# A change to a kernel

A Trainium2 kernel in raw Bass. Each change is traced through the code before it is run; then its result is given, and at the end why.

## The inputs

The reference program's inputs, by name, type and shape:

~~~text
x: float32 [32, 128, 1024]
ctx_4096: float32 [32, 128, 1024]
L0_xattn_Wq: float32 [128, 128]
L0_xattn_bq: float32 [128]
L0_xattn_Wk: float32 [128, 128]
L0_xattn_bk: float32 [128]
L0_xattn_Wv: float32 [128, 128]
L0_xattn_bv: float32 [128]
L0_xattn_Wo: float32 [128, 128]
L0_xattn_bo: float32 [128]
L0_xattn_gn_w: float32 [128]
L0_xattn_gn_b: float32 [128]
L1_xattn_Wq: float32 [1024, 1024]
L1_xattn_Aq: float32 [1024, 16]
L1_xattn_Bq: float32 [16, 1024]
L1_xattn_Wk: float32 [1024, 256]
L1_xattn_Ak: float32 [1024, 16]
L1_xattn_Bk: float32 [16, 256]
L1_xattn_Wv: float32 [1024, 256]
L1_xattn_Av: float32 [1024, 16]
L1_xattn_Bv: float32 [16, 256]
L1_xattn_Wo: float32 [1024, 1024]
L1_xattn_Ao: float32 [1024, 16]
L1_xattn_Bo: float32 [16, 1024]
~~~

## The kernel

This version passes the check below. Parts that the changes do not touch are left out, as marked.

~~~python
from contextlib import ExitStack
import concourse.bass as bass
from concourse import mybir
F32 = mybir.dt.float32
F32R = mybir.dt.float32r
BF16 = mybir.dt.bfloat16
ALU = mybir.AluOpType
ACT = mybir.ActivationFunctionType
AX_X = mybir.AxisListType.X
P = 128
BANK = 512
DMA = 16
def xattn_two_layers(nc, x, ctx_4096, ctx_turned, first_layer, wkv_in, w_units, factors_kv, factors_q, factors_o, out):
    B, E, L = x.shape
    HID = L
    KV = wkv_in.shape[2] // 2
    NC = HID // P
    HALF = HID // 2
    H0, D0 = 8, E // 8
    NH, HD = 32, HID // 32
    NKV = KV // HD
    GROUP = NH // NKV
    GQ = P // HD
    NQ = NKV // GQ
    HEADS = GQ * GROUP
    RING = 3
    HALVES = B * NQ
    GB = 4
    NG = B // GB
    PAIRS = B // 2
    PRODUCTS = 7
# ... lines 32 to 37 left out
    with ExitStack() as ctx:
# ... lines 39 to 115 left out
        BOTH_ROWS, THIRD_ROWS = slice(0, 2 * HD), slice(2 * HD, 3 * HD)
        PIECE = 2 * GROUP * BANK * 4
        at[0] = shared
        hT_place = at[0]
        hT = [sb(f"hT{i}", [P, 2, 2, NC, 2 * P], F32R) for i in range(2)]
        q_place = at[0]
        q_part = [sb(f"q_part{i}", [P, 2, GB, 2, P], F32R) for i in range(2)]
        q_stack = [sb(f"q_stack{i}", [3 * HD + 2, GQ, GROUP, P], F32R) for i in range(RING)]
# ... lines 124 to 126 left out
        c_sb = sb("c_sb", [P, 4, BANK])
        op = {0: sb("op0", [P, 2, GROUP, P], F32R)}
        last_place = at[0]
        op[1] = sb("op1", [P, 2, GROUP, P], F32R)
        maxes = sb("maxes", [P, GB * GB * NQ, GQ, GROUP])
        sums = sb("sums", [P, GB * GB * NQ, GQ, GROUP])
# ... lines 133 to 142 left out
        def tile_at(name, place, dtype=F32):
            at[0] = place
            return sb(name, [P, GROUP, BANK], dtype)
        w_blk = [tile_at(f"w_blk{i}", block_place[i]) for i in range(4)]
        w_sum = {m: tile_at(f"w_sum{m}", place) for m, place in sum_place.items()}
# ... lines 148 to 150 left out
        wo = [[tile_at(f"wo{m}_{part}", place[m], F32R) for part, place in enumerate((hi_place, lo_place))]
              for m in range(PRODUCTS)]
        at[0] = hT_place + PIECE
        for m in range(2, 6):
            op[m] = sb(f"op{m}", [P, 2, GROUP, P], F32R)
        assert at[0] == hT_place + 2 * PIECE
        at[0] = q_place
        s2_sb = sb("s2_sb", [P, BANK])
        h_blk = [sb(f"h_blk{i}", [P, BANK]) for i in range(2)]
        lse_rows = sb("lse_rows", [P, 1, 2, P])
        at[0] = q_place + 4 * 2 * GB * 2 * P
        op[6] = sb("op6", [P, 2, GROUP, P], F32R)
        h_blk += [sb(f"h_blk{i}", [P, BANK]) for i in (2, 3)]
        banks = [ctx.enter_context(nc.psum_tensor(f"bank{i}", [P, 2 * BANK], F32)) for i in range(4)]
        def bank(i):
            return banks[i // 2][:, i % 2 * BANK:(i % 2 + 1) * BANK]
# ... lines 167 to 169 left out
        S = {n: ctx.enter_context(nc.semaphore(n)) for n in (
# ... lines 171 to 175 left out
            "yT_hi", "yT_lo", "ysum", "gram_mm", "gram_m", "gram_h", "gram_turn", "gram", "t1_mm", "t1", "sbq",
            "s_mm", "s_sb", "s_max", "s_neg", "s_exp", "s_rec", "att", "n1_mm", "n1", "mix_mm",
            "mix", "mix_hi", "mix_lo", "xbias", "x_hi", "x_lo", "mx_mm", "bn", "agg", "st",
            "st1_mm", "dev", "nm", "st2", "st2_mm", "ve", "pow", "gsc", "gbi", "h", "kv_mm",
            "kv", "kv_keys", "kT_mm", "kT_hi", "kT", "h_out0", "h_out1", "kv_out0", "kv_out1", "stack_ones",
            "h_in0", "h_in1", "hT_mm", "hT_hi", "hT_lo", "q_mm", "q_hi", "q_lo", "q_out0", "q_out1",
# ... lines 182 to 188 stand in the diff
            "ident_zero", "mask_zero", "ident", "above", "mask", "half", "avg", "stats"))}
        units = [("kv", c, 0) for c in range(NC)]
        units += [("q", c, half) for c in range(NC) for half in range(2)]
        units += [("o", *of) for c in range(GROUP) for of in ((c, 0), (c, 1), (c + GROUP, 1), (c + GROUP, 0))]
        N_UNITS = len(units)
        FIRST_Q, FIRST_O = NC, NC + 2 * NC
# ... lines 195 to 197 left out
        POOL_LOWER = tuple(n for n in range(NC) if n not in LOWER)
        FACTOR_ROWS, A_LOWER, B_LOWER = slice(0, 3 * HD), slice(HD, 2 * HD), slice(2 * HD, 3 * HD)
# ... lines 200 to 207 left out
        def prep_parts(n):
# ... lines 209 to 212 left out
            hi, lo = (wq[:, half * GROUP:(half + 1) * GROUP, part, c, :].rearrange(
                "p j (g d) -> p g j d", g=GQ) for part in range(2))
            return raw.rearrange("p (g j d) -> p g j d", g=GQ, j=GROUP), hi, lo
# ... lines 216 to 227 left out
        small = {key: bank(6 + i % 2) for i, (key, _, _) in enumerate(small_uses)}
        small_freed = {key: small_uses[i - 2][1:] for i, (key, _, _) in enumerate(small_uses) if i >= 2}
        for n in range(NC):
            small["prep", n] = bank((4, 5, 0, 1)[n % 4])
            if n >= 4:
                small_freed["prep", n] = ("prep_merged", n - 3)
        for b in range(B - 1):
            small["kT", b] = bank(3)[:, 2 * P:4 * P]
# ... lines 236 to 239 left out
        QUERY_SLOTS = 4 * NC * NG
        STEP = 16
        END = QUERY_SLOTS + STEP * PAIRS
        PRODUCT_SLOTS = {i: (m, part) for m, both in enumerate(((0, 1), (2, 3), (4, 5), (7, 8), (9, 10), (11, 12), (13, 15)))
                         for part, i in enumerate(both)}
        AHEAD = 19
        FIRST_SCORES, LAST_TURN, LAST_EARLY = 24, QUERY_SLOTS - 4 * NC, QUERY_SLOTS - AHEAD - 5
        def step_of(w):
            return divmod(w - QUERY_SLOTS, STEP)
        LOG_GROUPS = ((0, 1, 2, 3), (4, 5), (6,), (7,))
        SCORE_UNITS = HALVES * GROUP
        score_slot, score_at, log_slot, log_steps = {}, {}, {}, set()
        rest = 0
        for w in range(FIRST_SCORES, END):
            n = len(score_slot)
            pair, i = step_of(w)
            chunk = len(log_slot)
            if chunk < len(LOG_GROUPS) and n >= GB * NQ * GROUP * (LOG_GROUPS[chunk][-1] + 1):
# ... lines 258 to 260 left out
                elif i == 0:
                    log_slot[chunk] = w + 7
                    log_steps.add(pair)
            if n == SCORE_UNITS or w < rest:
# ... lines 265 to 267 left out
            elif w < QUERY_SLOTS:
# ... lines 269 to 274 left out
        assert log_slot[1] < QUERY_SLOTS - AHEAD and len(score_slot) == SCORE_UNITS and len(log_slot) == len(LOG_GROUPS)
        log_at = {w: chunk for chunk, w in log_slot.items()}
        LOG_ADD, LOG_TURN, LOG_ROWS, LOG_OUT = 2, 5, 6, 7
        def log_chunk(w, after):
            return log_at.get(w - after)
        def again_slot(n):
            w = QUERY_SLOTS - AHEAD + n
            pair, i = step_of(w)
            return w if pair not in log_steps or not 5 <= i < 9 else w - i + (5, 5, 6, 6)[i - 5]
        again_at = {}
        for n in range(HALVES * GQ):
            again_at.setdefault(again_slot(n), []).append(n)
        values_at = {QUERY_SLOTS - AHEAD + GQ * (k - 2) + (7 if k >= 2 else 4 + k): k for k in range(HALVES)}
        context_at = {QUERY_SLOTS - AHEAD + GQ * k + 5: k for k in range(HALVES)}
        turn_at = {i - 4: i for i in range(4, 8)}
        turn_at |= {11 + 2 * i: 8 + i for i in range(8)}
        turn_at |= {4 * NC * (g - 1) + 4 * i + 1: 8 * g + i for g in range(2, NG) for i in range(8)}
# ... lines 292 to 295 left out
        for i in range(2 * B):
            turn_freed[i] = last_in.get(turn_bank(i), -1) + 1
# ... lines 298 to 302 left out
        def score_bank(n):
            return bank(5 + n % 3 if score_slot[n] < LAST_EARLY else 6 + n % 2)
        EARLY_SCORES = sum(w < LAST_EARLY for w in score_slot.values())
        score_freed = {}
        last_in = {}
        for n in range(SCORE_UNITS):
            where = 5 + n % 3 if n < EARLY_SCORES else 6 + n % 2
            score_freed[n] = last_in.get(where, -1) + 1
            last_in[where] = n
# ... lines 312 to 323 stand in the diff
        for n in range(SCORE_UNITS):
            score_place[n] = n % 8 if score_slot[n - n % 2] < FIRST_STACK_LAST else n % GROUP
            place_freed[n] = last_in.get(score_place[n], -1) + 1
            last_in[score_place[n]] = n
        TWO_STACKS = sum(score_slot[n - n % 2] < FIRST_STACK_LAST for n in score_slot)
        def place_in(n):
# ... lines 330 to 332 left out
        def queries_out(k):
            b, q = divmod(k, NQ)
            return (NC * (b // GB) + GROUP * q + GROUP) // 2 - 1
        WO_LOADS = {QUERY_SLOTS + w: i for i, w in enumerate((-31, -28, -23, -18))}
        WO_UPPER = {}
        for m, halves in enumerate(((-24, -23), (-11, -10), (-7, -6), (-3, -2), (0, 1), (4, 5), (8, 9))):
            for half, w in enumerate(halves):
                WO_UPPER.setdefault(QUERY_SLOTS + w, []).append((m, half))
        WO_LOWER = {}
        for m, halves in enumerate(((-18, -17), (-8, -7), (-4, -3), (-2, -1), (6, 7), (8, 9), (10, 11))):
            for half, w in enumerate(halves):
# ... lines 344 to 346 left out
        for n in range(0, SCORE_UNITS, 2):
# ... lines 348 to 354 left out
        for n in range(0, HALVES * GQ, 2):
            if n >= 2 * GQ:
                w = again_slot(n + 1 - 2 * GQ) + 1
            elif n >= GQ:
# ... lines 359 to 363 left out
        for k in range(HALVES):
# ... lines 365 to 369 left out
        def log_columns(chunk):
            first = LOG_GROUPS[chunk][0] % GB * GB * NQ
            return slice(first, first + GB * NQ * len(LOG_GROUPS[chunk]))
        def hT_tile(i):
            b, half = divmod(i, 2)
            return [hT[(b // GB + 1) % 2][:, b % GB // 2, part, GROUP * half:GROUP * (half + 1), b % 2 * P:(b % 2 + 1) * P]
                    for part in range(2)]
        def turned(i):
            return bank(turn_bank(i)).rearrange("p (c n) -> p c n", c=GROUP)
        def op_part(m, part):
            return op[m][:, part, :, :].rearrange("p j n -> p (j n)")
        def yT_chunks(half):
            return slice(0, NC) if half is None else slice(4 * half, 4 * half + 4)
        def tensor_program(pe):
# ... lines 384 to 466 left out
            def mixed_x(b):
                if b == 0:
                    pe.wait_ge(S["prep_merged"], NC)
                if b >= 2:
                    pe.wait_ge(S["h"], b - 1)
                if b == B - 1:
                    pe.wait_ge(S["hT_lo"], 3)
                pe.wait_ge(S["mix_hi"], b + 1)
                for part, xs in ((0, x_hi), (0, x_lo), (1, x_hi)):
                    if part:
                        pe.wait_ge(S["mix_lo"], b + 1)
                    elif xs is x_hi:
# ... lines 479 to 481 left out
                    for half in range(2):
                        of = slice(half * BANK, (half + 1) * BANK)
# ... lines 484 to 486 left out
            def turn_h(i):
                b, half = divmod(i, 2)
                if turn_freed[i]:
                    pe.wait_ge(S["hT_lo"], turn_freed[i])
                elif turn_bank(i) == 3:
# ... lines 492 to 494 left out
                elif turn_bank(i) > 3:
                    pe.wait_ge(S["h"], B - 2)
                elif turn_bank(i) == 2:
                    pe.wait_ge(S["kv"], B)
                pe.wait_ge(S[f"h_in{b % 2}"], DMA * (b // 2 + 1))
                for c in range(GROUP):
                    m = pe.transpose(bank(turn_bank(i))[:, c * P:(c + 1) * P],
                                     h_in[b % 2][:, (GROUP * half + c) * P:(GROUP * half + c + 1) * P], ident[:])
                m.then_inc(S["hT_mm"], 1)
            def project_first(w):
                both, quarter = divmod(w, 4)
                if w == 0:
                    pe.wait_ge(S["prep_lo"], 2 * NC)
                    pe.wait_ge(S["h"], B - 1)
                if quarter < 2:
                    pe.wait_ge(S["hT_lo"], 4 * both + 3 + quarter)
                u = quarter // 2
                for c in range(quarter % 2 * GROUP, quarter % 2 * GROUP + GROUP):
                    for part, of in ((0, 0), (1, 0), (0, 1)):
                        m = pe.matmul(bank(u)[:, 2 * both * P:2 * (both + 1) * P], wq[:, u, part, c, :], hT[1][:, both, of, c, :],
                                      start=c == 0 and part == 0 and of == 0, stop=c == NC - 1 and of == 1)
                if both and quarter % 2:
                    m.then_inc(S["q_mm"], 1)
            def project_q(w):
                u, quarter = divmod(w, 4)
                group, block = divmod(u, NC)
                if quarter == 0:
                    pe.wait_ge(S["hT_lo"], 8 * (group + 1))
                    pe.wait_ge(S["q_lo"], u - 1)
                for c in (2 * quarter, 2 * quarter + 1):
                    for part, of in ((0, 0), (1, 0), (0, 1)):
                        m = pe.matmul(bank(u % 2).rearrange("p (a n) -> p a n", a=2), wq[:, block, part, c, :],
                                      hT[(group + 1) % 2][:, :, of, c, :],
                                      start=c == 0 and part == 0 and of == 0, stop=c == NC - 1 and of == 1)
                if quarter == 3:
                    m.then_inc(S["q_mm"], 1)
            def project_o(pair, m, part):
                done = READS * pair
                if part == 0:
# ... lines 534 to 576 stand in the diff
                    mm.then_inc(S["o_mm"], 1)
            def scores(n):
                k, g = divmod(n, GQ)
                place = score_place[n]
                if n == 0:
                    pe.wait_ge(S["h"], B)
# ... lines 583 to 586 left out
                if n % 2 == 0:
                    pe.wait_ge(S[f"score_in{place // 2}"], place_in(n))
                if score_freed[n]:
                    pe.wait_ge(S["exp"], GQ * score_freed[n])
                for j in range(GROUP):
                    m = pe.matmul(score_bank(n)[:, j * P:(j + 1) * P], q_stack[place // GQ][SCORE_ROWS, g, j, :],
                                  k_stack[SCORE_ROWS, k % 2, g, :], start=True, stop=True)
                m.then_inc(S["sc_mm"], 1)
            def turn_log(chunk):
                before = sum(len(groups) for groups in LOG_GROUPS[:chunk])
                columns = log_columns(chunk)
# ... lines 598 to 600 left out
                elif chunk:
                    pe.wait_ge(S["lse_lo"], chunk)
                else:
                    pe.wait_ge(S["hT_lo"], turn_freed[8])
                for i in range(len(LOG_GROUPS[chunk])):
                    first = columns.start + i * GB * NQ
                    m = pe.transpose(bank(3)[:, i * P:(i + 1) * P],
                                     maxes[:, first:first + GB * NQ, :, :].rearrange("p h g j -> p (h g j)"), ident[:])
                m.then_inc(S["lse_mm"], 1)
            def scores_again(n):
# ... lines 611 to 613 left out
                if n < 2:
                    pe.wait_ge(S["exp"], GQ * EARLY_SCORES)
                else:
                    pe.wait_ge(S["st_exp"], n - 1)
# ... lines 618 to 621 left out
                pe.matmul(again_bank(n), k_stack[STACK_ROWS, 2 + k % 2, g, :],
                          again_stack(k)[STACK_ROWS, g, :, :].rearrange("p j n -> p (j n)"),
                          start=True, stop=True).then_inc(S["st_mm"], 1)
            def context(k, w):
# ... lines 626 to 629 left out
                pe.wait_ge(S["st_exp"], GQ * (k + 1))
                for g in range(GQ):
                    m = pe.matmul(bank(3)[g * HD:(g + 1) * HD, :], v_in[:, k % 2, g, :],
                                  probT[:, (GQ * k + g) % PROBS, :], start=True, stop=True)
                m.then_inc(S["pv_mm"], 1)
            def keep_on(n):
                for _ in range(n):
                    pe.transpose(bank(3)[:, 3 * P:4 * P], ident[:], ident[:])
# ... lines 638 to 716 left out
        def scalar_program(act):
            def round_factor(m, second, half=None):
# ... lines 719 to 723 left out
                act.copy(lora[m][FACTOR_ROWS, of], lora_raw[m][FACTOR_ROWS, of]).then_inc(
                    S["lora_b_hi" if second else "lora_a_hi"], 1)
            def round_yT(b, half=None):
# ... lines 727 to 733 left out
                act.copy(yT[b % 2][:, of, 0, :], yT_in[b % 2][:, of, :]).then_inc(S["yT_hi"], 1)
            def prep_round(n):
# ... lines 736 to 742 left out
                act.copy(hi, raw).then_inc(S["prep_hi"], 1)
            def out_hi(m, half):
                of = slice(2 * half, 2 * half + 2)
                if half == 0:
# ... lines 747 to 750 left out
                    act.wait_ge(S["q_mm"], NC * (NG - 1) + (1, 5, 6, 7, 8, 8, 8)[m])
                act.copy(wo[m][0][:, of, :], wo_raw[m][:, of, :]).then_inc(S["wo_hi"], 1)
            def begin_gram(b):
# ... lines 754 to 757 left out
                act.copy(gram_mixed[:], bank(3)[:, P:2 * P]).then_inc(S["gram_m"], 1)
            def split_x(b):
# ... lines 760 to 762 left out
                act.copy(x_hi[:], x_in[b % 2][:]).then_inc(S["x_hi"], 1)
# ... lines 764 to 778 left out
            def round_mix(b):
                act.wait_ge(S["mix"], b + 1)
                act.copy(mix_split[:, 0, :], mix[:]).then_inc(S["mix_hi"], 1)
# ... lines 782 to 785 left out
            def evacuate_n1(b):
# ... lines 787 to 789 left out
                act.copy(n1[:], small["n1", b][:, 0:P]).then_inc(S["n1"], 1)
# ... lines 791 to 796 left out
            def evacuate_kv(b):
# ... lines 798 to 800 left out
                act.copy(kv_sb[b % 2][:, 0:KV].rearrange("p (q d g) -> p q d g", q=NQ, d=HD),
                         bank(2)[:, 0:KV].rearrange("p (q g d) -> p q d g", q=NQ, g=GQ)).then_inc(S["kv_keys"], 1)
                act.copy(kv_sb[b % 2][:, KV:2 * KV], bank(2)[:, KV:2 * KV]).then_inc(S["kv"], 1)
            def evacuate_kT(b):
# ... lines 805 to 807 left out
                act.copy(kT_sb[b % 2][:, :, 0, :], small["kT", b][:, 0:KV].rearrange("p (q t) -> p q t", q=NQ)).then_inc(S["kT_hi"], 1)
            def round_hT(i):
# ... lines 810 to 812 left out
                act.copy(hT_tile(i)[0], turned(i)).then_inc(S["hT_hi"], 1)
            def exponents(n):
# ... lines 815 to 820 left out
                for j in range(GROUP):
                    part = score_bank(n)[:, j * P:(j + 1) * P]
                    act.activation(part, part, ACT.Exp, bias=negs[:, n % RING, j:j + 1], scale=SCORE1,
                                   accum_out=sums[:, score_column(k), g, j:j + 1]).then_inc(S["exp"], 1)
            def logarithms(chunk):
                part = sums[:, log_columns(chunk), :, :].rearrange("p h g j -> p (h g j)")
                act.wait_ge(S["exp"], GQ * GROUP * GB * NQ * (LOG_GROUPS[chunk][-1] + 1))
                act.activation(part, part, ACT.Ln).then_inc(S["ln"], 1)
            def probabilities(n):
# ... lines 830 to 833 left out
                if n >= PROBS:
                    act.wait_ge(S["pv_mm"], (n - PROBS) // GQ + 1)
                act.wait_ge(S["st_mm"], n + 1)
                act.activation(probT[:, n % PROBS, :], again_bank(n), ACT.Exp, scale=SCORE1).then_inc(S["st_exp"], 1)
            def evacuate_context(k):
                if k == 0:
                    act.wait_ge(S["hT_mm"], 2 * B)
# ... lines 841 to 854 stand in the diff
                round_yT(0, half)
            round_factor("kv", False, 1)
            prep_round(0)
            begin_gram(0)
            prep_round(1)
            sum_y(0)
            prep_round(2)
            scale_bias(0)
            for n in range(3, NC):
# ... lines 864 to 902 left out
            round_hT(3)
            write_h(B - 2)
            evacuate_kT(B - 1)
            for w in range(END + 1):
                for n in again_at.get(w - 1, ()):
# ... lines 908 to 916 stand in the diff
                    write_h(B - 1)
                for part in WO_UPPER.get(w, ()):
                    out_hi(*part)
                if w in log_at:
                    logarithms(log_at[w])
                if w in score_at:
                    exponents(score_at[w])
        def vector_program(dve):
            def lower_part(m, rows, of):
                return dve.tensor_tensor(lora[m][rows, of], lora_raw[m][rows, of], f32(lora[m][rows, of]), ALU.subtract)
            def lower_a(m):
                dve.wait_ge(S["lora_a_hi"], 3)
                lower_part(m, A_LOWER, slice(0, HID)).then_inc(S["lora_a_lo"], 1)
            def lower_b(m):
                dve.wait_ge(S["lora_b_hi"], MODULES[m])
                lower_part(m, B_LOWER, slice(HID, HID + COLS[m])).then_inc(S["lora_b_lo"], 1)
# ... lines 933 to 939 left out
            def prep_merge(n):
# ... lines 941 to 947 left out
                dve.scalar_tensor_tensor(raw, small["prep", n], LORA_SCALE, raw, ALU.mult, ALU.add).then_inc(S["prep_merged"], 1)
            def begin_gram(b):
# ... lines 950 to 952 left out
                dve.tensor_tensor(gram[:], bank(3)[:, 0:P], gram_mixed[:], ALU.add).then_inc(S["gram_h"], 1)
            def finish_gram(b):
                dve.wait_ge(S["gram_h"], b + 1)
                dve.wait_ge(S["gram_turn"], b + 1)
                dve.tensor_tensor(gram[:], small["gram", b][:, 0:P], gram[:], ALU.add).then_inc(S["gram"], 1)
            def evacuate_t1(b):
                dve.wait_ge(S["ysum"], b + 1)
                dve.wait_ge(S["t1_mm"], b + 1)
                dve.scalar_tensor_tensor(t1[:], bqk[:, 1, :], y_sum[:, b % 2:b % 2 + 1], small["t1", b][:, 0:P],
                                         ALU.mult, ALU.add).then_inc(S["t1"], 1)
            def partition_stats(b):
# ... lines 964 to 970 left out
                dve.tensor_scalar(st, mv[:, 0:1], xbias[b % 2], None, ALU.add).then_inc(S["st"], 1)
            def deviation(b):
# ... lines 973 to 977 left out
                dve.tensor_scalar(st2, dev, dev, mv[:, 1:2], ALU.mult, ALU.add).then_inc(S["st2"], 1)
            def norm_factors(b):
# ... lines 980 to 985 left out
                dve.tensor_scalar(ve, var, EPS, None, ALU.add).then_inc(S["ve"], 1)
            def norm_scale(b):
# ... lines 988 to 993 left out
                dve.tensor_scalar(gbi[b % 2], nm[b % 2], gsc[b % 2], gnb_col, ALU.mult, ALU.add).then_inc(S["gbi"], 1)
            def softmax0_begin(b):
# ... lines 996 to 1000 left out
                dve.scalar_tensor_tensor(att[:], small["s", b][:, 0:P], SCORE0, score_bias[:],
                                         ALU.mult, ALU.add).then_inc(S["s_sb"], 1)
# ... lines 1003 to 1011 left out
            def add_mix(b):
                ps = small["mix", b]
                dve.wait_ge(S["mix_mm"], b + 1)
                dve.tensor_tensor(mix[:], ps[:, 0:P], ident[:], ALU.add).then_inc(S["mix"], 1)
                dve.tensor_tensor(xbias[b % 2], ps[:, P:P + 1], bo_col, ALU.add).then_inc(S["xbias"], 1)
# ... lines 1017 to 1019 left out
            def split_hT(i):
                hi, lo = hT_tile(i)
                if i >= 8:
# ... lines 1023 to 1025 left out
                    if b % GB == 0 and i % 2 == 0 and b >= 2 * GB:
                        dve.wait_ge(S["q_mm"], NC * (b // GB - 1))
# ... lines 1028 to 1030 left out
                dve.tensor_tensor(lo, turned(i), f32(hi), ALU.subtract).then_inc(S["hT_lo"], 1)
# ... lines 1032 to 1035 left out
            def split_q(u):
                pair, of = divmod(u, 2)
                hi, lo = (q_part[pair % 2][:, part, :, of, :] for part in range(2))
                made = bank(u % 2).rearrange("p (b n) -> p b n", b=GB)
# ... lines 1040 to 1047 left out
                dve.tensor_scalar(hi, made, 1.0, None, ALU.mult).then_inc(S["q_hi"], 1)
                dve.wait_ge(S["q_hi"], u + 1)
                dve.tensor_tensor(lo, made, f32(hi), ALU.subtract).then_inc(S["q_lo"], 1)
            def maxima(n):
# ... lines 1052 to 1058 left out
                dve.tensor_reduce(largest, score_bank(n).rearrange("p (j t) -> p j t", j=GROUP), AX_X,
                                  ALU.max).then_inc(S["max"], 1)
                if n >= RING:
                    dve.wait_ge(S["exp"], GQ * (n - RING + 1))
                dve.wait_ge(S["max"], n + 1)
                dve.tensor_scalar(negs[:, n % RING, :], largest, -SCORE1, None, ALU.mult).then_inc(S["neg"], 1)
            def log_sums(chunk):
                part, top = (t[:, log_columns(chunk), :, :].rearrange("p h g j -> p (h g j)") for t in (sums, maxes))
                dve.wait_ge(S["max"], GROUP * GB * NQ * (LOG_GROUPS[chunk][-1] + 1))
                dve.wait_ge(S["ln"], chunk + 1)
                dve.scalar_tensor_tensor(top, part, 1.0 / SCORE1, top, ALU.mult, ALU.add).then_inc(S["lse"], 1)
            def log_split(chunk):
# ... lines 1071 to 1073 left out
                rows = bank(3)[:, 0:groups * P].rearrange("p (a n) -> p a n", a=groups)
                if chunk % 2:
                    dve.wait_ge(S[f"lse_out{chunk - 1}"], DMA)
                elif chunk:
                    dve.wait_ge(S["q_out0"], 2 * DMA * NC * NG // 4)
# ... lines 1079 to 1082 left out
            def out_lo(m, half):
                of = slice(2 * half, 2 * half + 2)
# ... lines 1085 to 1087 left out
                dve.tensor_tensor(wo[m][1][:, of, :], wo_raw[m][:, of, :], f32(wo[m][0][:, of, :]),
                                  ALU.subtract).then_inc(S["wo_lo"], 1)
            def split_op(pair, m):
                tile, made = {0: (c_sb[:, 0, :], 0), 1: (c_sb[:, 1, :], 0), 2: (s2_sb[:], 2), 3: (c_sb[:, 2, :], 3),
                              4: (c_sb[:, 0, :], 1), 5: (c_sb[:, 1, :], 4), 6: (c_sb[:, 3, :], 0)}[m]
                if made:
                    dve.wait_ge(S["comb"], 4 * pair + made)
                else:
                    dve.wait_ge(S["c"], 4 * pair + {0: 1, 1: 2, 6: 4}[m])
                if pair:
                    dve.wait_ge(S["o_mm"], PRODUCTS * (pair - 1) + m + 1)
                elif m == 1:
                    dve.wait_ge(S["lse_out1"], DMA)
                elif m == 6:
                    dve.wait_ge(S["q_out1"], 2 * DMA * NC * NG // 4)
                elif m:
                    dve.wait_ge(S["q_mm"], NC * NG)
                dve.tensor_scalar(op_part(m, 0), tile, 1.0, None, ALU.mult).then_inc(S["op_hi"], 1)
                dve.wait_ge(S["op_hi"], PRODUCTS * pair + m + 1)
                dve.tensor_tensor(op_part(m, 1), tile, f32(op_part(m, 0)), ALU.subtract).then_inc(S["op_lo"], 1)
            def combine(pair, which):
                a11, a12, a21, a22 = (c_sb[:, i, :] for i in range(4))
                if which == 1:
                    dve.wait_ge(S["c"], 4 * pair + 4)
                    dve.wait_ge(S["op_lo"], PRODUCTS * pair + 1)
                    dve.tensor_tensor(a11, a11, a21, ALU.subtract).then_inc(S["comb"], 1)
# ... lines 1114 to 1121 stand in the diff
                    dve.wait_ge(S["comb"], 4 * pair + 2)
                    dve.tensor_tensor(a21, a21, a22, ALU.add).then_inc(S["comb"], 1)
                else:
                    dve.wait_ge(S["op_lo"], PRODUCTS * pair + 2)
# ... lines 1126 to 1179 stand in the diff
                dve.tensor_tensor(lo, raw, f32(hi), ALU.subtract).then_inc(S["wkv_lo_dve"], 1)
            lower_b("kv")
            dve.wait_ge(S["lora_a_hi"], 1)
            lower_part("kv", A_LOWER, slice(0, BANK)).then_inc(S["lora_a_dve"], 1)
            rest_yT(0, 0)
            rest_yT(0, 1)
# ... lines 1186 to 1191 left out
            dve.scalar_tensor_tensor(score_bias[:], bqk[:, 1, :], bq_scaled[:], score_bias[:],
                                     ALU.mult, ALU.add).then_inc(S["score_bias"], 1)
# ... lines 1194 to 1248 left out
            for w in range(END + 1):
# ... lines 1250 to 1266 left out
                if chunk is not None:
                    log_sums(chunk)
                chunk = log_chunk(w, LOG_ROWS)
                if chunk is not None:
                    log_split(chunk)
                for part in WO_LOWER.get(w, ()):
# ... lines 1273 to 1279 stand in the diff
                        combine(pair, 2)
                        split_op(pair, 2)
                    if i == 1:
# ... lines 1283 to 1298 stand in the diff
                    if i == (9 if pair else 14):
                        split_op(pair + 1, 1)
        def gpsimd_program(pool):
            pool.memset(ident[:], 0.0).then_inc(S["const"], 1)
            pool.memset(score_bias[:], 0.0).then_inc(S["const"], 1)
            pool.wait_ge(S["const"], CONST["ident_zero"])
# ... lines 1305 to 1320 left out
            def out_sum(made, a, b):
                for c in range(GROUP):
                    done = pool.tensor_tensor(made[:, c, :], a[:, c, :], b[:, c, :], ALU.subtract)
                done.then_inc(S["wo_mix"], 1)
            def out_weights():
                b11, b12, b22, b21 = w_blk
                used = NC * (NG - 1)
# ... lines 1328 to 1343 left out
            def lower_a(m, first=0):
                of = slice(first, HID)
# ... lines 1346 to 1349 left out
            def lower_b(m):
                of = slice(HID, HID + COLS[m])
# ... lines 1352 to 1385 left out
        def sync_program(sp):
# ... lines 1387 to 1416 left out
            def finish_unit(n):
                m, c, half = units[n]
                if m == "o":
                    sp.wait_ge(S["prep_merged"], n + 1)
                    sp.dma_start(wo_dram[(n - FIRST_O) % 4, :, c % GROUP, :], w_raw[raw_of(n)][:]).then_inc(
# ... lines 1422 to 1439 left out
            def put_q(pair):
                group, of = divmod(pair, NC // 2)
                q, j = divmod(2 * of, GROUP)
                halves = q_dram.rearrange("(b q) p a n -> q p a b n", q=NQ)[
                    q, :, :, GB * group:GB * (group + 1), j * P:(j + 2) * P]
                sp.wait_ge(S["q_lo"], 2 * pair + 2)
# ... lines 1446 to 1452 left out
            def load_keys(place, k, done):
                sp.dma_start(f32(k_stack[BOTH_ROWS, place, :, :]).rearrange("r g t -> r (g t)"),
                             k_dram[k, 0].unsqueeze(1).to_broadcast([HD, 2, GQ * P])).then_inc(done, DMA)
                sp.dma_start(f32(k_stack[THIRD_ROWS, place, :, :]).rearrange("r g t -> r (g t)"),
                             k_dram[k, 1]).then_inc(done, DMA)
# ... lines 1458 to 1465 left out
            def load_stack(stack, k, g, done):
                places = f32(stack[:, g:g + 2, :, :]).rearrange("r g j n -> r g (j n)")
                rows = q_dram[k, g * HD:(g + 2) * HD].rearrange("(g d) a n -> g d a n", g=2)
                sp.dma_start(places[BOTH_ROWS], rows.rearrange("g d a n -> (d a) g n")).then_inc(done, DMA)
                sp.dma_start(places[THIRD_ROWS], rows[:, :, 0, :].rearrange("g d n -> d g n")).then_inc(done, DMA)
# ... lines 1471 to 1481 left out
            def load_again(n):
                k, g = divmod(n, GQ)
                if n >= 2 * GQ:
                    sp.wait_ge(S["st_mm"], n + 2 - 2 * GQ)
                elif n >= GQ:
# ... lines 1487 to 1490 left out
            def load_rows(k):
                group, of = divmod(k, GB * NQ)
                chunk = [group in groups for groups in LOG_GROUPS].index(True)
                if k >= 2:
                    sp.wait_ge(S["st_mm"], GQ * (k - 1))
# ... lines 1496 to 1500 left out
            def load_values(k):
                b, q = divmod(k, NQ)
                if k >= 2:
                    sp.wait_ge(S["pv_mm"], k - 1)
# ... lines 1505 to 1512 left out
            def load_wo(i):
                for last in range(N_UNITS - RAW, N_UNITS):
                    sp.wait_ge(S[f"wo_out{raw_of(last)}"], raw_out(last))
                sp.wait_ge(S["q_mm"], NC * (NG - 1))
                sp.dma_start(w_blk[i][:], wo_dram[i]).then_inc(S[f"wo_in{i}"], DMA)
            def block_of(pair, i):
                return 2 * pair + i // 2, slice((0, 1, 1, 0)[i] * BANK, ((0, 1, 1, 0)[i] + 1) * BANK)
            def load_block(pair, i):
                if pair >= PAIRS:
                    return
                b, of = block_of(pair, i)
                if pair:
                    sp.wait_ge(S[f"out{i}"], DMA * pair)
                else:
                    sp.wait_ge(S[f"q_out{i // 2}"], 2 * DMA * NC * NG // 4)
# ... lines 1528 to 1539 stand in the diff
                sp.dma_start(wkv_raw[:, chunks, :], wkv_in[:, chunks, :]).then_inc(S[f"wkv_in{i}"], DMA)
            load_factor("kv")
            load_yT(0)
            load_wkv(0)
            sp.dma_start(first[:], first_layer).then_inc(S["first_in"], DMA)
            load_wkv(1)
# ... lines 1546 to 1580 left out
            for w in range(END + 2):
                pair, i = step_of(w)
# ... lines 1583 to 1595 left out
                for k in again_rows_at.get(w, ()):
                    load_rows(k)
                for k in score_keys_at.get(w, ()):
                    load_score_keys(k)
                for n in score_load_at.get(w, ()):
                    load_queries(n)
                for n in again_load_at.get(w, ()):
# ... lines 1603 to 1632 left out
            for i in range(4):
                sp.wait_ge(S[f"out{i}"], DMA * (PAIRS + (i == 3)))
# ... lines 1635 to 1650 left out
def stacked(parts):
# ... lines 1652 to 1654 left out
    block = np.zeros((32, a0.shape[0] + cols), a0.dtype)
# ... lines 1656 to 1696 left out
~~~

## The check

Each version is built for the chip and then run in the instruction-level simulator with its race detector on. The run must end, and the outputs must be finite and agree with the reference within bounds. A version can fail by a data race, a semaphore race, a deadlock, NaN or inf, wrong values, a read of memory that it has not written, or a refusal by the build. The simulator fills memory that was never written with NaN and refuses most reads of bytes that still belong to an earlier tile. The race detector takes semaphore waits and drains, with what follows from them, as order. Queue order serves between TensorE's matmuls and transposes, except in the row-tile case below; on another engine it does not order a compute instruction's write after an earlier compute instruction's read, whatever the distance. It also counts as data races, when nothing orders them, two engines on one PSUM bank and 32-partition quadrant, reads included; two matmuls from different row tiles of one tiling mode into one bank and quadrant; and two Pool instructions in which different Q7 cores both read or both write the same 16 partitions, the cores being counted from each operand's start partition. A wait on an engine's compute instruction covers its earlier compute instructions. Most reads of SBUF or PSUM bytes last written under another tensor's name are refused, padding included.

## Change 1, to the kernel above

~~~diff
--- before.py
+++ after.py
@@ -182,7 +182,7 @@
             *(f"score_in{i}" for i in range(4)),
             "score_keys0", "score_keys1", *(f"again_in{i}" for i in range(4)), "rows_in0", "rows_in1", "v_in0", "v_in1", "sc_mm", "max", "neg", "exp",
             "ln", "lse", "lse_mm", "lse_hi", "lse_lo", "lse_out0", "lse_out1", "lse_out2", "lse_out3",
-            "st_mm", "st_exp", "pv_mm", "c", "comb", "op_hi", "op_lo", "o_mm", "kept", "o",
+            "st_mm", "st_exp", "pv_mm", "c", "comb", "op_hi", "op_lo", "o_mm", "o",
             "wo_in0", "wo_in1", "wo_in2", "wo_in3", "wo_hi", "wo_lo", "wo_mix",
             "h_blk0", "h_blk1", "h_blk2", "h_blk3", "out0", "out1", "out2", "out3")}
         CONST = {n: i + 1 for i, n in enumerate((
@@ -312,12 +312,11 @@
         def again_bank(n):
             return bank(4 + n % 2)
         def out_bank(pair, m):
-            if pair == PAIRS - 1 and m > 2:
-                return bank(m + 1)
-            return bank(2 if m in (0, 4) else (m in (2, 5)) ^ (pair % 2))
-        READS = 11
+            return bank(m % 2 ^ pair % 2)
+        READS = PRODUCTS
         LAST_PRODUCT = (PAIRS - 1, PRODUCTS - 1)
-        BLOCK_DONE = (2, 10, 8, 11)
+        BLOCK_DONE = (2, 6, 5, 7)
+        FRESH = (0, 1, 3)
         FIRST_STACK_LAST = LAST_EARLY - 4
         score_place, place_freed = {}, {}
         last_in = {}
@@ -534,43 +533,27 @@
                     pe.wait_ge(S["op_lo"], PRODUCTS * pair + m + 1)
                     if pair == 0:
                         pe.wait_ge(S["wo_lo"], 2 * (m + 1))
-                    if m == 0:
-                        if pair:
-                            pe.wait_ge(S["o"], done - 4)
-                        else:
-                            pe.wait_ge(S["hT_lo"], 2 * B)
-                    elif m == 1:
-                        if pair:
-                            pe.wait_ge(S["o"], done - 1)
-                        else:
-                            pe.wait_ge(S["q_lo"], NC * NG - 1)
-                    elif m == 2:
-                        if pair:
-                            pe.wait_ge(S["o"], done)
-                        else:
-                            pe.wait_ge(S["q_lo"], NC * NG)
-                    elif pair == PAIRS - 1:
-                        if m < 5:
-                            pe.wait_ge(S["st_exp"], HALVES * GQ)
-                        else:
-                            pe.wait_ge(S["exp"], GQ * SCORE_UNITS)
-                    elif m == 3:
-                        pe.wait_ge(S["o"], done + 2)
-                    elif m < 6:
-                        pe.wait_ge(S["o"], done + 3)
+                    if (pair, m) == LAST_PRODUCT:
+                        pe.wait_ge(S["o"], done + 6)
+                    elif m >= 2:
+                        pe.wait_ge(S["o"], done + m - 1)
+                    elif pair:
+                        pe.wait_ge(S["o"], done - 1 + m)
                     else:
-                        pe.wait_ge(S["o"], done + 6)
+                        pe.wait_ge(S["q_lo"], NC * NG - 1 + m)
+                place, fresh = out_bank(pair, m), m in FRESH
                 if (pair, m) == LAST_PRODUCT:
                     chunks, columns = range(GROUP), slice(part * 2 * P, (part + 1) * 2 * P)
-                    place = out_bank(pair, (m, 3)[part])
                     if part == 1:
-                        pe.wait_ge(S["o"], done + 6)
+                        pe.wait_ge(S["o"], done + 7)
+                        place, fresh = out_bank(pair, m - 1), True
                 else:
-                    chunks, columns, place = (2 * part, 2 * part + 1), slice(0, 4 * P), out_bank(pair, m)
+                    chunks, columns = (2 * part, 2 * part + 1), slice(0, 4 * P)
                 for c in chunks:
                     for of, w in ((0, 0), (0, 1), (1, 0)):
                         mm = pe.matmul(place[:, columns], op[m][:, of, c, :], wo[m][w][:, c, columns],
-                                       start=c == 0 and of == 0 and w == 0, stop=c == GROUP - 1 and of == 1)
+                                       start=fresh and c == 0 and of == 0 and w == 0,
+                                       stop=c == GROUP - 1 and of == 1, skip_group_check=not fresh)
                 if part == 0 and (pair, m) == LAST_PRODUCT:
                     mm.then_inc(S["o_mm"], 1)
                 if part == 1:
@@ -841,14 +824,8 @@
                 if k >= 4:
                     act.wait_ge(S["comb"], 4 * (k // 4 - 1) + (1, 4, 3, 2)[k % 4])
                     act.wait_ge(S["op_lo"], PRODUCTS * (k // 4 - 1) + (5, 6, 4, 7)[k % 4])
-                    if k % 4 == 2:
-                        act.wait_ge(S["o"], READS * (k // 4 - 1) + 3)
                 act.wait_ge(S["pv_mm"], k + 1)
                 act.copy(c_sb[:, k % 4, :], bank(3)).then_inc(S["c"], 1)
-            def keep_product(pair):
-                act.wait_ge(S["op_lo"], PRODUCTS * pair + 4)
-                act.wait_ge(S["o_mm"], PRODUCTS * pair + 1)
-                act.copy(c_sb[:, 2, :], out_bank(pair, 0)).then_inc(S["kept"], 1)
             round_factor("kv", True)
             round_factor("kv", False, 0)
             for half in range(2):
@@ -908,9 +885,6 @@
                     probabilities(n)
                 if w - 1 in context_at:
                     evacuate_context(context_at[w - 1])
-                pair, i = step_of(w)
-                if 0 <= pair < PAIRS and i == 2:
-                    keep_product(pair)
                 if w - 1 in turn_at and turn_at[w - 1] < 8:
                     round_hT(turn_at[w - 1])
                 if w == 4:
@@ -1114,8 +1088,6 @@
                 elif which == 2:
                     if pair == 0:
                         dve.wait_ge(S["q_out0"], 2 * DMA * NC * NG // 4)
-                    else:
-                        dve.wait_ge(S["o"], READS * (pair - 1) + 9)
                     dve.wait_ge(S["comb"], 4 * pair + 1)
                     dve.tensor_tensor(s2_sb[:], a22, a11, ALU.subtract).then_inc(S["comb"], 1)
                 elif which == 3:
@@ -1126,54 +1098,28 @@
                     dve.wait_ge(S["comb"], 4 * pair + 3)
                     dve.tensor_tensor(a12, a12, s2_sb[:], ALU.subtract).then_inc(S["comb"], 1)
             def add_out(pair, which):
-                def to(block, *terms):
-                    dve.tensor_tensor(block[:], *terms, ALU.add).then_inc(S["o"], 1)
                 done, products = READS * pair, PRODUCTS * pair
-                m1, m2, m3, m4, m5, m6 = (out_bank(pair, m) for m in range(1, PRODUCTS))
-                dve.wait_ge(S["o_mm"], products + {1: 1, 2: 2, 3: 3, 4: 3, 5: 4, 6: 4, 7: 5, 8: 5, 9: 5, 10: 6, 11: 7}[which])
-                if which == 1:
-                    dve.wait_ge(S["h_blk0"], DMA * (pair + 1))
-                    dve.wait_ge(S["kept"], pair + 1)
-                    to(h_blk[0], c_sb[:, 2, :], h_blk[0][:])
-                elif which == 2:
-                    dve.wait_ge(S["o"], done + 1)
-                    to(h_blk[0], m1, h_blk[0][:])
-                elif which == 3:
-                    dve.wait_ge(S["op_lo"], products + 3)
-                    dve.wait_ge(S["comb"], 4 * (pair + 1))
-                    to(s2_sb, m2, c_sb[:, 2, :])
-                elif which == 4:
-                    dve.wait_ge(S["h_blk1"], DMA * (pair + 1))
-                    dve.wait_ge(S["o"], done + 3)
-                    to(h_blk[1], s2_sb[:], h_blk[1][:])
-                elif which == 5:
-                    dve.wait_ge(S["h_blk2"], DMA * (pair + 1))
-                    to(h_blk[2], m3, h_blk[2][:])
-                elif which == 6:
-                    dve.wait_ge(S["o"], done + 4)
-                    to(h_blk[1], m3, h_blk[1][:])
-                elif which == 7:
-                    dve.wait_ge(S["o"], done + 4)
-                    to(s2_sb, m4, s2_sb[:])
-                elif which == 8:
-                    dve.wait_ge(S["o"], done + 7)
-                    to(h_blk[2], s2_sb[:], h_blk[2][:])
-                elif which == 9:
-                    dve.wait_ge(S["h_blk3"], DMA * (pair + 1))
-                    dve.wait_ge(S["o"], done + 7)
-                    to(h_blk[3], s2_sb[:], h_blk[3][:])
-                elif which == 10:
-                    dve.wait_ge(S["o"], done + 6)
-                    to(h_blk[1], m5, h_blk[1][:])
-                elif pair < PAIRS - 1:
-                    dve.wait_ge(S["o"], done + 9)
-                    to(h_blk[3], m6, h_blk[3][:])
+                block = (0, 0, 1, 2, 2, 1, 3)[which]
+                made = out_bank(pair, which)
+                if which in (0, 2, 3, 6):
+                    dve.wait_ge(S[f"h_blk{block}"], DMA * (pair + 1))
                 else:
-                    dve.wait_ge(S["o"], done + 9)
-                    for half in range(2):
-                        columns = slice(half * 2 * P, (half + 1) * 2 * P)
-                        dve.wait_ge(S["o_mm"], products + 7 + half)
-                        dve.tensor_tensor(h_blk[3][:, columns], (m6, m3)[half][:, columns], h_blk[3][:, columns], ALU.add).then_inc(S["o"], 1)
+                    dve.wait_ge(S["o"], done + {1: 1, 4: 4, 5: 3}[which])
+                halves = [slice(half * 2 * P, (half + 1) * 2 * P) for half in range(2)]
+                if (pair, which) == LAST_PRODUCT:
+                    for half, columns in enumerate(halves):
+                        dve.wait_ge(S["o_mm"], products + PRODUCTS + half)
+                        if half:
+                            dve.wait_ge(S["o"], done + 6)
+                        dve.tensor_tensor(h_blk[block][:, columns], out_bank(pair, which - half)[:, columns],
+                                          h_blk[block][:, columns], ALU.add).then_inc(S["o"], 1)
+                else:
+                    dve.wait_ge(S["o_mm"], products + which + 1)
+                    dve.tensor_tensor(h_blk[block][:], made, h_blk[block][:], ALU.add).then_inc(S["o"], 1)
+                    if (pair, which) == (PAIRS - 1, 4):
+                        dve.wait_ge(S["h_blk3"], DMA * PAIRS)
+                        dve.tensor_tensor(h_blk[3][:, halves[1]], made[:, halves[1]], h_blk[3][:, halves[1]],
+                                          ALU.add).then_inc(S["o"], 1)
             def prep_lower(n):
                 raw, hi, lo = prep_parts(n)
                 dve.wait_ge(S["prep_hi"], n + 1)
@@ -1273,7 +1219,7 @@
                     out_lo(*part)
                 pair, i = step_of(w)
                 if pair > 0 and i == 0:
-                    add_out(pair - 1, 11)
+                    add_out(pair - 1, 6)
                 if 0 <= pair < PAIRS:
                     if i == 0:
                         combine(pair, 1)
@@ -1283,16 +1229,16 @@
                         combine(pair, 3)
                         split_op(pair, 3)
                     if i == 2:
-                        add_out(pair, 1)
+                        add_out(pair, 0)
                         split_op(pair, 4)
                     if i == 3:
                         combine(pair, 4)
                         split_op(pair, 5)
                     if i == 4:
-                        add_out(pair, 2)
+                        add_out(pair, 1)
                         split_op(pair, 6)
-                    for which in {6: (3, 4), 9: (5, 6), 11: (7, 8, 9), 13: (10,)}.get(i, ()):
-                        add_out(pair, which)
+                    if i in (6, 9, 11, 13):
+                        add_out(pair, {6: 2, 9: 3, 11: 4, 13: 5}[i])
                 if -1 <= pair < PAIRS - 1:
                     if i == (5 if pair else 12):
                         split_op(pair + 1, 0)
@@ -1528,12 +1474,12 @@
                 sp.dma_start(h_blk[i][:], h_dram[b][:, of]).then_inc(S[f"h_blk{i}"], DMA)
             def write_block(pair, i):
                 b, of = block_of(pair, i)
-                sp.wait_ge(S["o"], READS * pair + BLOCK_DONE[i])
+                sp.wait_ge(S["o"], READS * pair + BLOCK_DONE[i] + (pair == PAIRS - 1 and i in (1, 3)))
                 if pair < PAIRS - 1 or i < 3:
                     sp.dma_start(out[b][:, of], h_blk[i][:]).then_inc(S[f"out{i}"], DMA)
                 else:
                     sp.dma_start(out[b][:, of][:, 0:2 * P], h_blk[i][:, 0:2 * P]).then_inc(S[f"out{i}"], DMA)
-                    sp.wait_ge(S["o"], READS * PAIRS + 1)
+                    sp.wait_ge(S["o"], READS * PAIRS + 2)
                     sp.dma_start(out[b][:, of][:, 2 * P:4 * P], h_blk[i][:, 2 * P:4 * P]).then_inc(S[f"out{i}"], DMA)
             def load_wkv(i):
                 chunks = slice(2 * i, 2 * i + 2)
~~~

### Trace

1. The diff, in order.
- Semaphore list: "kept" goes.
- `out_bank` becomes `bank(m % 2 ^ pair % 2)`. READS is 7, BLOCK_DONE is (2, 6, 5, 7), and FRESH is (0, 1, 3).
- `project_o`: new waits on "o", start only on fresh products, `skip_group_check`, and a new place for the last product's part 1.
- `evacuate_context`: the wait on "o" for c_sb[2] goes, and `keep_product` goes with its call.
- `combine` 2: the wait on "o" before the s2_sb write goes.
- `add_out`: seven cases, writing only h_blk and reading banks 0 and 1. The case numbers in its slots are renumbered.
- `write_block`: "o" targets shift by 1 or 2 for the last pair.

2. Is the algebra kept? The old code gave block 0 = m0+m1, s2 = m0+m2, block 1 = s2+m3+m5, block 2 = m3+m4+s2 and block 3 = s2+m4+m6. In pair 0 the new code puts m0, 2, 4, 6 in bank 0 and m1, 3, 5 in bank 1. Bank 0 holds in turn m0, m0+m2, m0+m2+m4 and then +m6. Bank 1 holds m1, then m3 (fresh), then m3+m5. With `block = (0, 0, 1, 2, 2, 1, 3)[which]`, block 0 gets m0 and m1, block 1 gets (m0+m2) and (m3+m5), block 2 gets m3 and (m0+m2+m4), and block 3 gets the sum of four. All four agree with the old sums.

3. Do the written-bits support this? The Trainium skill's PSUM page says that a first matmul clears the bits of the whole bank, and that later ones add where the bit is set. Vector reads change no bits, and the stop flag has no effect on them. Product 0 starts once, in part 0 at c=0, over 512 columns. Part 1 uses c=2, 3 with start false. Product 2 then finds all bits of its bank set. Another start in that bank before product 6 would break the chain. The fresh products 1 and 3 are odd and go to the other bank. `context` and `keep_on` write bank 3, `scores` in this phase banks 6 and 7, `scores_again` banks 4 and 5. None of these printed writers touches the chain. Each fresh product ends with its one stop matmul (c=3, of=1), so its read comes after a closed group.

4. Matmul waits against bank reads. "o" in an ordinary pair counts which+1 above done=7*pair. m=2 waits done+1 (read 0, even bank), m=3 done+2 (read 1, odd), m=4 done+3 (read 2, even), m=5 done+4 (read 3, odd), m=6 done+5 (read 4, even). Each names exactly the last reader of its bank.

5. Pair boundaries. Pair 1, m=0 uses bank 1, last read by pair 0's read 5, count 6. The wait is `done - 1 + m` = 6. m=1 uses bank 0, read last by read 6, count 7, and the wait is 7. For pair 0, m=0 in bank 0 waits q_lo NC*NG-1. Unit NC*NG-2 is even, in bank 0, and reaches that count. m=1 waits NC*NG for bank 1. The dropped wait on hT_lo 2*B belonged to bank 2, which products no longer use. Dropped st_exp and exp waits belonged to banks 4 to 7, likewise unused.

6. Last pair. Vector increments are: reads 0 to 3 give 1..4, read 4 gives 5 and the extra half add 6, read 5 gives 7, and the halves of read 6 give 8 and 9. Product 6 part 0 waits done+6, so both reads of the even bank are over. It adds into columns 0:256 only. Part 1 waits done+7, so read 5 of the odd bank is over; it starts fresh in `out_bank(pair, m - 1)`, columns 256:512. Is m0+m2+m4 lost for those columns? No: the extra add under `(PAIRS - 1, 4)` puts `made[:, halves[1]]` into h_blk[3] first. Half 1 then waits o_mm products+8 and o done+6, and reads `out_bank(pair, 5)`. Both parts increment o_mm, giving 7 and 8.

7. Output DMAs. Ordinary pairs: block 0 at 2 (read 1), block 2 at 5 (read 4), block 1 at 6 (read 5), block 3 at 7. Last pair: block 0 at 2, block 2 at 5, block 1 at 6+1=7, block 3's first half at 7+1=8 and its second at READS*PAIRS+2 = done+9. All match step 6. The first-half DMA reads columns 0:256 while half 1 writes the other columns, so they are disjoint.

8. Vector hazards on h_blk. Read 1 waits done+1 (block 0 written by read 0), read 4 done+4 (block 2 by read 3), read 5 done+3 (block 1 by read 2). The first touches 0, 2, 3, 6 wait for the block's load, and the early add in the last pair waits h_blk3 at DMA*PAIRS. Loads of the next pair wait out{i}, which follows the add. Each add has one PSUM and one SBUF input with equal shapes, which is legal.

9. Is s2_sb safe with the removed wait? In pair p, `combine` 2 overwrites it. Its earlier readers are split_op 2 (op_lo 7(p-1)+3) and `combine` 4 (comb 4p). `combine` 1 waits op_lo 7p+1 and `combine` 2 waits comb 4p+1. Both exceed those counts, and a wait on a compute instruction covers earlier compute instructions of the engine. No add reads or writes s2_sb any more. Pair 0 keeps its q_out0 wait.

10. Is c_sb[2] safe? Without `keep_product` only contexts, combines 1 and 3, and split_op 3 touch it. Context k%4==2 waits comb +3 and op_lo +4: `combine` 3 and split_op 3's last read. The removed "o" wait guarded only the kept copy. The other c_sb entries keep their waits.

11. Did a removed wait serve something else? `keep_product` also made Scalar wait op_lo and o_mm at i=2 of each pair. Scalar's later printed work has own waits: `out_hi` on q_mm, probabilities on st_mm and pv_mm. Guard lines 747 to 750 are left out.

12. Deadlock. Tensor slots for part 0 are 0, 2, 4, 7, 9, 11, 13; Vector adds 0..5 stand at 2, 4, 6, 9, 11, 13 and add 6 at the next pair's 0. m=2 (slot 4) needs add 0 (2), m=3 (7) needs 4, m=4 (9) needs 6, m=5 (11) needs 9, m=6 (13) needs 11, last part 1 (15) needs 13. Next m=0 needs 13 and next m=1 (slot 2) needs slot 0. Each add needs a product from an earlier slot: product 2 ends at 5 and is added at 6, product 5 ends at 12 and is added at 13. All point backwards. Does a new path through the loads close a cycle? m=2 now depends on h_blk0's load, whose SP slot is in lines left out. Vector waited for that load at slot 2 before too, and the write targets fall at the same Vector slots as before (4, 13, 11, next 0). No cycle appears. The last add 6 stands at w=END, inside `range(END + 1)`.

13. Weighing: banks, counts, algebra and overlays all close. The riskiest new access is the last product's fresh part 1 over the bank that read 5 uses, closed by `pe.wait_ge(S["o"], done + 7)` and by the early half add into h_blk[3]. What remains is unseen lines that may have leaned on removed waits. The forecast is a pass.

Verdict before the run: it passes the check (chance of passing: 88 in 100).

### Result

The version passed the check. It also gave the right result on a Trainium2 chip.

## Why change 1 passed

A near version failed with a data race:

~~~text
PsumBankConflict: PSUM bank conflict (core 0): DVE READ(bank0) and the earlier PE WRITE(bank0) both use PSUM bank 1, partitions 0-31, and nothing orders them: the earlier instruction is PE instruction #6353 and engine DVE is only synchronized with PE instructions through #6341.
Prior Instruction I-9182 :  PE Matmult out=[dt.float32@bank0_set+768:[[1024, 128], [1, 256]]] in=[dt.float32r@wo6_0_134_set+1792:[[2048, 128], [1, 256]], dt.float32r@op6_144_set+896:[[1024, 128], [1, 128]]] start_tensor_calc=False stop_tensor_calc=True tile_size=(128, 128) tile_position=(0, 0)  update:S[o_mm]++1
[cut]
~~~

From that version to this one (the hunks that bear on the fault; 2 others are left out):

~~~diff
--- before.py
+++ after.py
@@ -540,13 +542,17 @@
                     else:
                         pe.wait_ge(S["q_lo"], NC * NG - 1 + m)
+                place, fresh = out_bank(pair, m), m in FRESH
                 if (pair, m) == LAST_PRODUCT:
                     chunks, columns = range(GROUP), slice(part * 2 * P, (part + 1) * 2 * P)
+                    if part == 1:
+                        pe.wait_ge(S["o"], done + 7)
+                        place, fresh = out_bank(pair, m - 1), True
                 else:
                     chunks, columns = (2 * part, 2 * part + 1), slice(0, 4 * P)
                 for c in chunks:
                     for of, w in ((0, 0), (0, 1), (1, 0)):
-                        mm = pe.matmul(out_bank(pair, m)[:, columns], op[m][:, of, c, :], wo[m][w][:, c, columns],
-                                       start=m in FRESH and c == 0 and of == 0 and w == 0,
-                                       stop=c == GROUP - 1 and of == 1, skip_group_check=m not in FRESH)
+                        mm = pe.matmul(place[:, columns], op[m][:, of, c, :], wo[m][w][:, c, columns],
+                                       start=fresh and c == 0 and of == 0 and w == 0,
+                                       stop=c == GROUP - 1 and of == 1, skip_group_check=not fresh)
                 if part == 0 and (pair, m) == LAST_PRODUCT:
                     mm.then_inc(S["o_mm"], 1)
@@ -1100,13 +1106,19 @@
                 else:
                     dve.wait_ge(S["o"], done + {1: 1, 4: 4, 5: 3}[which])
+                halves = [slice(half * 2 * P, (half + 1) * 2 * P) for half in range(2)]
                 if (pair, which) == LAST_PRODUCT:
-                    for half in range(2):
-                        columns = slice(half * 2 * P, (half + 1) * 2 * P)
+                    for half, columns in enumerate(halves):
                         dve.wait_ge(S["o_mm"], products + PRODUCTS + half)
-                        dve.tensor_tensor(h_blk[block][:, columns], made[:, columns], h_blk[block][:, columns],
-                                          ALU.add).then_inc(S["o"], 1)
+                        if half:
+                            dve.wait_ge(S["o"], done + 6)
+                        dve.tensor_tensor(h_blk[block][:, columns], out_bank(pair, which - half)[:, columns],
+                                          h_blk[block][:, columns], ALU.add).then_inc(S["o"], 1)
                 else:
                     dve.wait_ge(S["o_mm"], products + which + 1)
                     dve.tensor_tensor(h_blk[block][:], made, h_blk[block][:], ALU.add).then_inc(S["o"], 1)
+                    if (pair, which) == (PAIRS - 1, 4):
+                        dve.wait_ge(S["h_blk3"], DMA * PAIRS)
+                        dve.tensor_tensor(h_blk[3][:, halves[1]], made[:, halves[1]], h_blk[3][:, halves[1]],
+                                          ALU.add).then_inc(S["o"], 1)
             def prep_lower(n):
                 raw, hi, lo = prep_parts(n)
~~~

The easiest place to break is the end of the last pair, where product 6 is written and read in two column halves. `add_out` waits `products + PRODUCTS + half`, so half 0's Vector read starts once part 0 is done and may run beside part 1's matmuls. By the rule in the check and on the Trainium skill's PSUM page, two engines on one bank and quadrant conflict even at disjoint columns.

The near version put both parts in `out_bank(pair, m)`. Its message shows this: the op6 matmul writes 256 columns at `bank0_set+768`, bank 1's upper half, and Vector is synchronized only through #6341. #6353 lies 12 matmuls later, which is part 1's length (4 chunks times 3). The reader is likely half 0's add; the message does not name the add.

Here `place, fresh = out_bank(pair, m - 1), True` sends part 1 to the other bank, after `pe.wait_ge(S["o"], done + 7)` has ended product 5's read there. A fresh start loses the running sum for columns 256:512, so the `(PAIRS - 1, 4)` add first puts it into `h_blk[3]`. Product 6 part 0 waits `done + 6` for that read, and half 1 waits `done + 6` before adding on top.

The trace in hindsight. The forecast was right. Step 6 decided it: it traced part 1's other bank, the waits `done + 6` and `done + 7`, and the early half add that keeps the sum. It did not state the risk the near version met, half 0's read beside part 1's writes in one bank; step 13 named only product 5's read. Steps 4, 5, 7, 9, 10 and 12 recount correctly. Step 3 rested on printed bank writers only, step 11 on guard lines left out, and step 12 on load slots left out. The pass in the simulator settles those doubts for ordering and deadlock, and the chip run gave the right result.

To carry over. When a matmul result is written and read in column halves so that reads overlap later writes, check that the halves lie in different PSUM banks, not just different columns. If one half moves to a fresh bank, check that any sum accumulated in the old bank for those columns is added elsewhere before the output.
